# A change to a kernel

A Trainium2 kernel in raw Bass. Each change is traced through the code before it is run; then its result is given, and at the end why.

## The inputs

From the reference program:

~~~python
kernel_name = 'mk_macaron_d1_jaxref_r8_7b21a2'
_drawn_inputs = setup_inputs
def setup_inputs(seed: int=0):
    np.random.seed(seed)
    _w = jnp.asarray
    def _L0_attn_setup():
        import jax, jax.numpy as jnp
        import numpy as np
        HIDDEN = 256
        N_HEADS = 16
        N_KV_HEADS = 4
        HEAD_DIM = 128
        THETA = 10000.0
        MASK_NEG = -2.3819763e+38
        def apply_rotary_emb(x, theta=THETA):
            B, S, H, D = x.shape
            half = D // 2
            freqs = 1.0 / theta ** (jnp.arange(0, D, 2, dtype=jnp.float32) / D)
            ang = jnp.arange(S, dtype=jnp.float32)[:, None] * freqs[None, :]
            cos = jnp.cos(ang)[None, :, None, :]
            sin = jnp.sin(ang)[None, :, None, :]
            xf = x.astype(jnp.float32)
            x1, x2 = (xf[..., :half], xf[..., half:])
            real = x1 * cos - x2 * sin
            imag = x1 * sin + x2 * cos
            return jnp.concatenate([real, imag], axis=-1).astype(x.dtype)
        key = jax.random.key(seed)
        k1, k2, k3 = jax.random.split(key, 3)
        B, S = (2, 256)
        lim_qkv = 1.0 / np.sqrt(HIDDEN)
        lim_o = 1.0 / np.sqrt(N_HEADS * HEAD_DIM)
        x = jax.random.normal(k1, (B, S, HIDDEN), dtype=jnp.float32)
        Wqkv = jax.random.uniform(k2, (HIDDEN, (N_HEADS + 2 * N_KV_HEADS) * HEAD_DIM), minval=-lim_qkv, maxval=lim_qkv, dtype=jnp.float32)
        Wo = jax.random.uniform(k3, (N_HEADS * HEAD_DIM, HIDDEN), minval=-lim_o, maxval=lim_o, dtype=jnp.float32)
        return {'x': x, 'Wqkv': Wqkv, 'Wo': Wo}
    _L0_attn_in = _L0_attn_setup()
    def _L0_ffn_setup():
        import jax, jax.numpy as jnp
        import numpy as np
        B, T, D, F, E, K = (2, 128, 256, 96, 16, 2)
        key = jax.random.key(seed)
        k0, k1, k2, k3, k4 = jax.random.split(key, 5)
        scale = 0.02
        return {'x': jax.random.normal(k0, (B, T, D), dtype=jnp.float32), 'router_w': jax.random.normal(k1, (D, E), dtype=jnp.float32) * scale, 'gate_w': jax.random.normal(k2, (E, D, F), dtype=jnp.float32) * scale, 'up_w': jax.random.normal(k3, (E, D, F), dtype=jnp.float32) * scale, 'down_w': jax.random.normal(k4, (E, F, D), dtype=jnp.float32) * scale}
    _L0_ffn_in = _L0_ffn_setup()
    _d = {'L0_attn_x': _L0_attn_in['x'], 'L0_attn_Wqkv': _L0_attn_in['Wqkv'], 'L0_attn_Wo': _L0_attn_in['Wo'], 'L0_ffn_router_w': _L0_ffn_in['router_w'], 'L0_ffn_gate_w': _L0_ffn_in['gate_w'], 'L0_ffn_up_w': _L0_ffn_in['up_w'], 'L0_ffn_down_w': _L0_ffn_in['down_w']}
    _x0 = _d['L0_attn_x']
    _d['L0_attn_x'] = jax.random.normal(jax.random.fold_in(jax.random.key(seed), 1), (4, 512, 256), dtype=_x0.dtype)
    del _x0
    return _d
def setup_inputs(seed=0):
    import zlib
    import numpy as np
    out = dict(_drawn_inputs(seed))
    spreads = {}
    factors = {'L0_ffn_router_w': 8.0,
     'L0_ffn_gate_w': 7.789,
     'L0_ffn_up_w': 7.719,
     'L0_ffn_down_w': 7.69}
    for name, (base, spread) in spreads.items():
        noise = np.random.default_rng([zlib.crc32(name.encode()), seed]).standard_normal(out[name].shape)
        drawn = base * np.exp(spread * noise) if base else spread * noise
        out[name] = jnp.asarray(drawn.astype(out[name].dtype))
    for name, factor in factors.items():
        out[name] = (out[name] * factor).astype(out[name].dtype)
    return out
~~~

## The kernel

This version passes the check below. Parts that the changes do not touch are left out, as marked.

~~~python
from contextlib import ExitStack
import concourse.bass as bass
import numpy as np
from concourse import mybir
F32 = mybir.dt.float32
# ... lines 6 to 11 stand in the diff
P = 128
EPS = 1e-5
TOP = 3.4028234e38
class Pool:
    def __init__(self, z, p, n, b0, b1, tiles, halves):
        self.p, self.n, self.b0, self.b1, self.tiles, self.halves = p, n, b0, b1, tiles, halves
        self.nt = (b1 - b0) * z.T
        self.t0 = b0 * z.T
        self.nh = self.nt // 2
        self.pairs = 2 * self.nt * P
        self.tokens = n * z.N + self.t0
        self.ns = z.E - 1 + -(-(2 * self.nt * P - (z.E - 1)) // P)
        self.end = tiles + self.ns
class Sizes:
    def __init__(self, x, wqkv, wo, router, gate):
        self.B, self.S, self.D = x
        self.E, _, self.F = gate
        self.T = self.S // P
# ... lines 30 to 33 left out
        self.N = self.B * self.T
# ... lines 35 to 41 left out
def program(nc, A, z, ctx):
    B, S, D, E, F, T, K, G, KV, N = z.B, z.S, z.D, z.E, z.F, z.T, z.K, z.G, z.KV, z.N
    pools = []
    for n, b0, b1 in ((0, 0, 1), (0, 1, B), (1, 0, B - 1), (1, B - 1, B)):
        before = pools[-1] if pools else None
        pools.append(Pool(z, len(pools), n, b0, b1, before.end if before else 0,
                          before.halves + before.nh if before else 0))
    MT = max(q.nt for q in pools)
    NFIRST = pools[1].end
    def sb(name, shape, dt, at=ctx):
        return at.enter_context(nc.sbuf_tensor("sb_" + name, shape, dt))
    def sem(name):
        return ctx.enter_context(nc.semaphore(name))
# ... lines 55 to 59 left out
    def routing(at, name):
        nt = MT if name == "C" else N
        return {
            "L": sb("L" + name, [P, MT * E], F32, at),
            "cf": sb("cf" + name, [P, K * E + E + 1], F32, at),
            "stats": sb("fstats" + name, [P, nt, 6], F32, at),
            "mv": sb("fmv" + name, [P, 5, nt], F32, at),
            "rs": sb("frs" + name, [P, 4, nt], F32, at),
            "lm": sb("lm" + name, [P, 5 if name == "C" else 7, MT], F32, at),
# ... lines 69 to 71 left out
            "lg": sb("lg" + name, [P, 3, MT * E], F32, at),
            "mb": sb("mb" + name, [P, 2, MT * E], BF16, at),
            "cb": sb("cb" + name, [P, 2 * P + MT * E + T * E], BF16, at),
            "ex": sb("ex" + name, [P, 7, E], F32, at),
            "exi": sb("exi" + name, [P, 2, E], I32, at),
            "pf": sb("pf" + name, [P, 2, MT], F32, at),
# ... lines 78 to 80 left out
    RW = D + 1
    with ExitStack() as own:
        sb("wF_below", [P, 40, 512], F32, own)
        lxC = sb("lxC", [P, 1, 512], F32, own)
        C = routing(own, "C")
# ... lines 86 to 93 left out
    wgt = sb("wgt", [P, N], F32)
# ... lines 95 to 100 left out
    mv = sb("mv", [P, 5, T], F32)
    rs = sb("rs", [P, 4, T], F32)
# ... lines 103 to 117 left out
    rinv = sb("rinv", [P, 4, G], F32)
    ps = ctx.enter_context(nc.psum_tensor("ps", [P, 8, 512], F32))
    xs = [nc.dram_tensor(f"xs{n}", (pools[n].pairs + P, RW), F32) for n in range(2)]
# ... lines 121 to 126 stand in the diff
    zero_set = sem("zero_set")
    zero_out = [sem(f"zero_out{n}") for n in range(2)]
    w_hi = sem("w_hi")
# ... lines 130 to 136 left out
    stat_step = sem("stat_step")
# ... lines 138 to 140 left out
    xn_done = [sem(f"xn_done{p}") for p in range(4)]
# ... lines 142 to 144 left out
    logit_done = sem("logit_done")
    lcopy_done = sem("lcopy_done")
    gap_done = sem("gap_done")
# ... lines 148 to 151 left out
    to_done = sem("to_done")
# ... lines 153 to 155 left out
    weight_done = sem("weight_done")
    first_in = [sem(f"first_in{r}") for r in range(FR)]
    second_set = sem("second_set")
    scattered = [sem(f"scattered{p}") for p in range(4)]
    xg_in = [sem(f"xg_in{r}") for r in range(XR)]
    xt_ps = sem("xt_ps")
# ... lines 162 to 168 left out
    y_evac = sem("y_evac")
    y_out = [sem(f"y_out{r}") for r in range(RING)]
    acc_in = [sem(f"acc_in{t}") for t in range(N)]
# ... lines 172 to 198 left out
    SBANK, TBANK, OBANK, WBANK, JBANK = 0, 3, 5, 6, 7
# ... lines 200 to 210 left out
    KCOL, VCOL, VALUES = G, G + 1, G + 2
# ... lines 212 to 254 left out
    def group_order(engine, g, table=None, first=False):
# ... lines 256 to 327 left out
        at = (col % 2) * D + k * P
# ... lines 329 to 331 left out
        at = (hq % 2) * D
# ... lines 333 to 335 left out
        at = (EVEN, ODD)[n] + 3
# ... lines 337 to 352 left out
    def tile_at(q, s):
# ... lines 354 to 356 left out
        flat, base = ((wF_flat, 20 * 512), (wA_flat, 27 * 512))[q.n]
        return flat[:, base + r * RW:base + (r + 1) * RW]
    def rows_of(q):
        if q.p == 2:
            return rowC[:]
        flat, at = (wF_flat, 24 * 512 + q.t0 * RW) if q.n == 0 else (wA_flat, 24 * 512)
        return flat[:, at:at + q.nt * RW].rearrange("p (j c) -> p j c", c=RW)
    def row(q, j):
        return rows_of(q)[:, j, 0:D]
    def a0_row(t):
        return xf[:].rearrange("p k s -> p (k s)")[:, t * D:(t + 1) * D]
# ... lines 368 to 380 stand in the diff
        return per_token(q, "lm", (5 if q.p == 0 else 3) + i)
    def onehot(q, i):
# ... lines 383 to 389 stand in the diff
    def upper(q):
        return ROUTE[q.p]["cb"][:, 0:P]
    def ones(q):
        return ROUTE[q.p]["cb"][:, P:2 * P]
    def resets(q):
        at = 2 * P if q.nt == MT else 2 * P + MT * E
        return ROUTE[q.p]["cb"][:, at:at + q.nt * E]
    def lx(q, h):
# ... lines 398 to 416 stand in the diff
        return ps[:, rank_bank(q), 2 * MT * E:2 * MT * E + E]
    def copies(q, h):
        return (1, 2, 3 + h, 3 + pools[2].nh)[q.p]
    def x_at(s):
        return ps[:, XBANKS[s % 2], 0:K * P]
# ... lines 422 to 438 left out
    def spread(items, extra, start=0.0, end=1.0):
        items = list(items)
        L = len(items)
        at = [int(L * (start + (end - start) * j / max(len(extra), 1))) for j in range(len(extra))]
# ... lines 443 to 448 left out
    def turn_of(engine, b):
# ... lines 450 to 468 left out
                    items = spread(items, [("power", 0, 2 * B)], 0.8, 0.85)
            out += items
# ... lines 471 to 477 stand in the diff
        "act": {0: [(0, 0.4, range(0, 8))], 1: [(0.13, 0.28, range(12, 16))]},
        "dve": {0: [(0.73, 0.74, range(0, 2)), (0.87, 0.89, range(2, 4)), (0.92, 0.98, range(4, 6))], 1: [(0.48, 0.86, range(12, 19))], 2: [(0.17, 0.51, range(20, 23))]},
# ... lines 480 to 495 left out
    def third_bank(h):
        g, i, j = LOGIT_AFTER[h]
        return TBANK + (tiles_before(g * T + i) + j + 1) % 2
# ... lines 499 to 501 left out
    def third_pool(engine, g, items):
        due = [(int(len(items) * (start + (end - start) * j / len(steps))), n)
               for start, end, steps in SHARES[engine].get(g, []) for j, n in enumerate(steps)]
        out, after = [], AFTER[engine].get(g, {})
        for at, (what, k, n) in enumerate(items):
            out += [("third", 0, step) for place, step in due if place == at]
            out.append((what, k, n))
            step = after.get(f"{what},{k - (g or KV) * T},{n}")
# ... lines 510 to 519 left out
    def steps(n):
        first, second = pools[2 * n:2 * n + 2]
# ... lines 522 to 529 left out
        at = 36 * 512 + (s % RING) * D
# ... lines 531 to 573 left out
    def _(sp):
        def router_constants(q):
            sp.dma_start(ROUTE[q.p]["cf"][:], A["cf"]).then_inc(cf_in, 16)
        def rank_constants(q):
            sp.dma_start(ROUTE[q.p]["cb"][:], A["cb"]).then_inc(cb_in, 16)
# ... lines 579 to 653 left out
    def _(act):
# ... lines 655 to 663 left out
        def normalise(q, j):
            mv_q, rs_q = ROUTE[q.p]["mv"][:, 4], ROUTE[q.p]["rs"][:, 1]
            t = q.t0 + j
            if q.p < 2:
                act.wait_ge(ln_done, 1)
                at = t
            elif j < early.shape[2]:
                act.wait_ge(ln_done, 1 + j // T + 1)
                mv_q, rs_q, at = early[:, 0], early[:, 1], j
            else:
                act.wait_ge(ln_done, B)
                at = j - early.shape[2]
            if q.p == 2:
                act.wait_ge(proj_done, projected(0 if j < EARLY_ROWS else 1))
            nc.scalar.activation(row(q, j), x[:, t // T, t % T], ACT.Identity, bias=mv_q[:, at:at + 1],
                                 scale=rs_q[:, at:at + 1]).then_inc(xn_done[q.p], 1)
        def lx_copy(q, h):
            at = q.halves + h
            act.wait_ge(lt_done, at + 1)
            if at >= 2:
                act.wait_ge(logit_done, at if q.p == 2 else at - 1)
            nc.scalar.activation(lx(q, h), ps[:, lx_bank(q, h)], ACT.Copy).then_inc(lx_done, 1)
# ... lines 686 to 734 left out
        def ax_part(b, kk, n):
            act.wait_ge(proj_done, n + 1)
            nc.scalar.activation(xh_at(kk), ps[:, JBANK], ACT.Copy).then_inc(proj_act, 1)
        def task(b, k, col, counts=None):
            c = counts_of(b, k, col, counts)
            bank = bank_of_task(k, c)
# ... lines 741 to 744 left out
            if col == VCOL:
                act.wait_ge(rope_sum, c[1] - slot_left(col))
                nc.scalar.activation(ropeB[:, rope_slot(col)], ps[:, bank], ACT.Copy).then_inc(proj_act, 1)
                return
            if col == VALUES:
                if k >= 0:
                    act.wait_ge(pv_done, b * PB + max(tiles_before(g * T - T), 1))
                nc.scalar.activation(v_at(g, 0), ps[:, bank], ACT.Copy).then_inc(proj_act, 1)
# ... lines 753 to 760 left out
            nc.scalar.activation(ropeB[HP:P, slot], ps[0:HP, bank], ACT.Copy, scale=scale).then_inc(proj_act, 1)
        def rope_hi(b, k, col, counts=None):
# ... lines 763 to 768 left out
            first, dst, part = (first_k(g), k_at(g, 0), slice(0, S)) if col == KCOL else \
# ... lines 770 to 772 left out
        def exp(b, k, h):
# ... lines 774 to 776 left out
            own = prob[k % 2][:, h, 0:(i + 1) * P]
            nc.scalar.activation(own, own, ACT.Exp, scale=-1.0, bias=nmax[:, k % 2, h:h + 1],
                                 accum_out=ssum[:, k % 2, h:h + 1]).then_inc(exp_done, 1)
        def pt_his(b, k, j):
# ... lines 781 to 785 left out
            nc.scalar.activation(pT_at(tb, 0), ps[:, TBANK + tb % 2], ACT.Copy).then_inc(pt_hi, 1)
        def a_his(b, k):
# ... lines 788 to 790 left out
            nc.scalar.activation(a_at(k, 0), ps[:, OBANK], ACT.Copy).then_inc(a_hi, 1)
# ... lines 792 to 819 left out
        for h in range(pools[0].nh):
            lx_copy(pools[0], h)
        for j in range(4):
            normalise(pools[1], j)
        gap_tanh(pools[0])
# ... lines 825 to 834 stand in the diff
        for b in range(B - 1):
            do(b, turn_of("act", b))
        do(B - 1, tail_of("act"))
        experts(1)
    @block.vector
    def _(dve):
        def link(ins):
            ins.then_inc(stat_step, 1)
            chain["n"] += 1
            dve.wait_ge(stat_step, chain["n"])
        def step(ins):
            ins.then_inc(stat_step, 1)
            chain["n"] += 1
        def settle():
            dve.wait_ge(stat_step, chain["n"])
# ... lines 850 to 860 left out
        def rsqrt_start(m, q):
            v, y = q[:, 0], q[:, 1]
            settle()
            nc.vector.scalar_tensor_tensor(q[:, 0], m[:, 3], 1.0 / D, m[:, 4], ALU.mult, ALU.add).then_inc(var_done, 1)
            chain["norms"] += 1
        def rsqrt_step(q):
            v, y, a, b2 = q[:, 0], q[:, 1], q[:, 2], q[:, 3]
            dve.wait_ge(power_done, chain["norms"])
            link(nc.vector.tensor_tensor(a, y, y, ALU.mult))
            link(nc.vector.scalar_tensor_tensor(b2, a, -0.5, v, ALU.mult, ALU.mult))
            link(nc.vector.scalar_tensor_tensor(y, b2, 1.5, y, ALU.add, ALU.mult))
        def normalise(b, t0, done):
            for t in (t0, t0 + 1):
# ... lines 874 to 883 stand in the diff
            nc.vector.scalar_tensor_tensor(m[:, 4], m[:, 0], -1.0, q[:, 1], ALU.mult, ALU.mult).then_inc(ln_done, 1)
        def rows(q, first, last):
            r = ROUTE[q.p]
            if q.p == 3:
# ... lines 888 to 935 stand in the diff
        def places(q, part):
            r = ROUTE[q.p]
            te, end, base, scratch, count, first, back = (r["ex"][:, i] for i in range(7))
            place = r["L"][:, 0:q.nt * E]
            if part == 0:
# ... lines 941 to 943 left out
                link(nc.vector.tensor_tensor(first, end, count, ALU.subtract))
            elif part == 1:
                nc.vector.scalar_tensor_tensor(
                    place.rearrange("p (e t) -> p e t", e=E),
                    first.rearrange("p (e o) -> p e o", o=1).broadcast_to([P, E, q.nt]), 1.0,
                    ranks_at(q).rearrange("p (e t) -> p e t", e=E), ALU.mult, ALU.add).then_inc(rank_read, 1)
# ... lines 950 to 970 stand in the diff
                link(nc.vector.scalar_tensor_tensor(r["cnt"][:, 1:2], slot_index(q), float(P), r["cnt"][:, 1:2], ALU.mult,
# ... lines 972 to 985 stand in the diff
            tanh = gap(q, 1)
            step(nc.vector.tensor_scalar(row_weights(q), tanh, 0.25, 0.25, ALU.mult, ALU.add))
            nc.vector.tensor_scalar(wgt[:, q.t0:q.t0 + q.nt], tanh, -0.25, 0.25, ALU.mult, ALU.add)\
              .then_inc(weight_done, 1)
            settle()
        def weights_low(u):
            hi, rest, raw = unit(u)
            dve.wait_ge(w_hi, u + 1)
            nc.vector.tensor_tensor(rest, raw, hi.bitcast(F32), ALU.subtract).then_inc(w_lo, 1)
        def h(s):
            dve.wait_ge(silu_done, s + 1)
            nc.vector.tensor_tensor(sg[:, s % 2], sg[:, s % 2], gu_ps(s)[:, F:2 * F], ALU.mult).then_inc(h_done, 1)
        def evacuate(q, s):
# ... lines 999 to 1001 left out
            nc.vector.tensor_scalar(yo(s), y_at(s), tile_at(q, s)[:, D:D + 1], None, ALU.mult).then_inc(y_evac, 1)
        def first_norm(i):
# ... lines 1004 to 1011 left out
            if i in (21, 22):
                for t in range(2 * (i - 21), 2 * (i - 20)):
                    ins = nc.vector.tensor_scalar(a0_row(t), x[:, 0, t], mv[:, 0, t:t + 1], rs[:, 1, t:t + 1],
                                                  ALU.subtract, ALU.mult)
                ins.then_inc(axn_done, 1)
# ... lines 1017 to 1030 left out
        def last_pool(i):
# ... lines 1032 to 1038 left out
            elif i == 3:
                rsqrt_start(m, s)
                rsqrt_step(s)
# ... lines 1042 to 1048 stand in the diff
            elif i == 18:
                shares(q)
                places(q, 0)
            elif 19 <= i < 23:
                places(q, i - 18)
        def experts(n):
            for q, i, at in steps(n):
# ... lines 1056 to 1062 left out
                    x_add(B - 1, UB - 1, 3)
                    dve.wait_ge(xadd_done, G * UB * B)
                if has_tile(n, at - 2):
# ... lines 1066 to 1073 stand in the diff
                elif q.p == 2:
                    last_pool(i)
                elif q.p == 3 and ADD_FROM <= i:
                    gather_add(i - ADD_FROM)
        def gather_add(j):
# ... lines 1079 to 1083 left out
            nc.vector.tensor_tensor(xs_t, xs_t, gathered(j), ALU.add).then_inc(gadd_done, 1)
        def third(n):
# ... lines 1086 to 1113 left out
        def early_norm(b, n):
# ... lines 1115 to 1125 left out
            else:
                own = slice(b * T, (b + 1) * T)
                nc.vector.scalar_tensor_tensor(early[:, 0, own], mv[:, 0], -1.0, rs[:, 1], ALU.mult, ALU.mult)
                nc.vector.tensor_copy(early[:, 1, own], rs[:, 1]).then_inc(ln_done, 1)
        def task(b, k, col, counts=None):
            c = counts_of(b, k, col, counts)
            g = k // T + 1
            bank = bank_of_task(k, c)
# ... lines 1134 to 1138 left out
            if col == VALUES:
                dve.wait_ge(proj_act, c[0] + 1)
                nc.vector.tensor_tensor(v_at(g, 1), ps[:, bank], v_at(g, 0).bitcast(F32), ALU.subtract).then_inc(proj_dve, 1)
# ... lines 1142 to 1146 left out
            nc.vector.scalar_tensor_tensor(xf[:, rope_slot(col)], ps[:, bank], 1.0 if col == KCOL else SCALE, cos[:],
                                           ALU.mult, ALU.mult).then_inc(proj_dve, 1)
# ... lines 1149 to 1154 left out
        def maximum(b, k, h):
# ... lines 1156 to 1164 left out
            parts = added.shape[1]
# ... lines 1166 to 1169 left out
        def pt_los(b, k, j):
# ... lines 1171 to 1173 left out
            nc.vector.tensor_tensor(pT_at(tb, 1), ps[:, TBANK + tb % 2], pT_at(tb, 0).bitcast(F32), ALU.subtract).then_inc(pt_lo, 1)
# ... lines 1175 to 1179 left out
        def a_los(b, k):
            dve.wait_ge(a_hi, b * UB + k + 1)
            nc.vector.tensor_tensor(a_at(k, 1), ps[:, OBANK], a_at(k, 0).bitcast(F32), ALU.subtract).then_inc(a_lo, 1)
        def x_add(b, k, h):
# ... lines 1184 to 1190 left out
            nc.vector.scalar_tensor_tensor(x[:, b, i], ps[:, wo_bank(b, k, h // 2), at:at + D], rinv[:, k % 4, h:h + 1],
                                           x[:, b, i], ALU.mult, ALU.add).then_inc(xadd_done, 1)
# ... lines 1193 to 1229 left out
        def sort_norm(q):
# ... lines 1231 to 1237 left out
            if q.p == 0:
                rsqrt_step(s)
                rows(q, 0, T)
        def second_norm():
            m, s = (O[name][:, :, T:N] for name in ("mv", "rs"))
            rsqrt_step(s)
# ... lines 1244 to 1259 stand in the diff
            places(pools[1], part)
        experts(0)
        do(0, head_of("dve"))
# ... lines 1263 to 1269 left out
    def _(pool):
        def power(n, r):
            pool.wait_ge(var_done, n + 1)
            nc.gpsimd.tensor_tensor(r[:, 1], r[:, 0], exponent[:, 0:r.shape[2]], ALU.pow).then_inc(power_done, 1)
        def place_of(q, k, t):
# ... lines 1275 to 1289 stand in the diff
                nc.gpsimd.indirect_dma_start(out=xs[q.p][:], out_offset=place_of(q, 0, n), in_=rows_of(q)[:, n],
# ... lines 1291 to 1301 stand in the diff
            if j == gathers_of(q)[0]:
                pool.wait_ge(pos_done, q.p + 1)
                for r in range(RING):
                    pool.wait_ge(y_out[r], stored(last_in(r, q.end)))
            where = bass.IndirectOffsetOnAxis(ap=pos[:, k, t:t + 1], axis=0)
            if n == 1:
                if q.p == 2:
                    pool.wait_ge(y_evac, pools[3].tiles + min(j + 1, pools[3].ns - 1))
                if j >= GR:
                    pool.wait_ge(gadd_done, j - GR + 1)
                nc.gpsimd.indirect_dma_start(out=gathered(j), out_offset=None, in_=ys[q.p][:],
                                             in_offset=where).then_inc(gat_in[j % GR], 16)
# ... lines 1314 to 1316 left out
            nc.gpsimd.indirect_dma_start(out=x[:, t // T, t % T], out_offset=None, in_=ys[q.p][:], in_offset=where,
                                         compute_op=ALU.add).then_inc(acc_in[t], 16)
        def rope(b, k, col, counts=None):
# ... lines 1320 to 1324 left out
            nc.gpsimd.tensor_tensor(ropeB[:, slot], ropeB[:, slot], sin[:], ALU.mult).then_inc(rope_mul, 1)
            pool.wait_ge(rope_mul, c[1] + 1)
            pool.wait_ge(proj_dve, c[2] + 1)
            nc.gpsimd.tensor_tensor(xf[:, slot], xf[:, slot], ropeB[:, slot], ALU.add).then_inc(rope_sum, 1)
# ... lines 1329 to 1336 left out
        def do(b, items):
            for what, k, n in items:
# ... lines 1339 to 1346 left out
                elif what == "third":
                    scatter(pools[2], n)
        nc.gpsimd.memset(exponent[:], -0.5).then_inc(exponent_set, 1)
        pool.wait_ge(exponent_set, 1)
# ... lines 1351 to 1358 stand in the diff
        pool.wait_ge(tab_in, 32)
        for r in range(G + 1):
            rope(0, -1, FIRST[r], counts=first_counts(r))
# ... lines 1362 to 1372 left out
    def _(pe):
        def mm(out, lhsT, rhs, start, stop):
            return nc.tensor.matmul(out, lhsT, rhs, start=start, stop=stop)
# ... lines 1376 to 1382 stand in the diff
                pe.wait_ge(lx_done, at)
            elif at >= 2:
                pe.wait_ge(lx_done, at - 1)
            for t in range(2):
                for k in range(K):
                    ins = nc.tensor.transpose(ps[:, lx_bank(q, h), (t * K + k) * P:(t * K + k + 1) * P],
                                              row(q, 2 * h + t)[:, k * P:(k + 1) * P], ident[:])
            ins.then_inc(lt_done, 1)
        def logits(q, h):
# ... lines 1392 to 1395 left out
            for t in range(2):
                for k in range(K):
                    columns = router_w(q, k).rearrange("p (o e) -> p o e", o=1).broadcast_to([P, P // E, E])
                    ins = mm(logits_of(q, h, t), lx(q, h)[:, (t * K + k) * P:(t * K + k + 1) * P], columns,
                             k == 0, k == K - 1)
            ins.then_inc(logit_done, 1)
            if q.p == 2:
                third["logits"] = copies(q, h)
        def ranks(q):
# ... lines 1405 to 1414 left out
            mm(counts_at(q), ones(q), by_tile[:, :, q.nt - 1], True, True).then_inc(rank_done, 1)
        def expert_of(q, s):
            return nc.values_load(tab[s:s + 1, q.p:q.p + 1], engines=[mybir.EngineType.PE], min_val=0, max_val=E - 1,
                                  skip_runtime_bounds_check_because="the table holds the least of E - 1 and a count")
        def tile_transposes(q, s):
            pe.wait_ge(xg_in[s % XR], loaded(s))
            for k in range(K):
                ins = nc.tensor.transpose(x_at(s)[:, k * P:(k + 1) * P], tile_at(q, s)[:, k * P:(k + 1) * P], ident[:])
# ... lines 1423 to 1429 stand in the diff
                         k == 0, k == K - 1)
            ins.then_inc(gu_done, 1)
        def h_transpose(s):
            pe.wait_ge(h_done, s + 1)
            nc.tensor.transpose(h_at(s), sg[:, s % 2], ident[:]).then_inc(ht_ps, 1)
        def down(q, s, e):
# ... lines 1436 to 1438 left out
            if s >= 1:
                pe.wait_ge(y_evac, s)
            mm(y_at(s), hT[0:F, s % 2], dn_w(q.n, e * D, D), True, True).then_inc(y_ps, 1)
        def beside(q, i):
            if q.p == 1 and i - q.ns in BESIDE["pe"]:
                do(0, BESIDE["pe"][i - q.ns])
            elif q.p == 1 and i == 23:
                pe.wait_ge(axn_done, 2)
                for kk in range(K):
                    for t in range(T):
                        ins = nc.tensor.transpose(ps[:, A0BANKS[kk], t * P:(t + 1) * P],
                                                  a0_row(t)[:, kk * P:(kk + 1) * P], ident[:])
                ins.then_inc(a0T_done, 1)
# ... lines 1452 to 1494 left out
        def ax_transposes(b, kk, c):
# ... lines 1496 to 1498 left out
            for t in range(T):
                ins = nc.tensor.transpose(ps[:, JBANK, t * P:(t + 1) * P], work[:, t * D + kk * P:t * D + (kk + 1) * P], ident[:])
            ins.then_inc(proj_done, 1)
        def task(b, k, col, counts=None):
# ... lines 1503 to 1506 left out
            bank = bank_of_task(k, c)
            g = (k // T + 1) % KV
            if col == VALUES:
                pe.wait_ge(proj_act, c[0])
                for t in range(T):
                    ins = nc.tensor.transpose(ps[:, bank, t * P:(t + 1) * P], ropeB[:, rope_slot(VCOL), t * P:(t + 1) * P],
                                              ident[:])
            else:
                o = ps[:, bank]
                for kk in range(K):
                    mm(o, qkv_w(g, col, kk, 0), xh_at(kk), kk == 0, False)
                    mm(o, qkv_w(g, col, kk, 1), xh_at(kk), False, False)
                    ins = mm(o, qkv_w(g, col, kk, 0), xl_at(kk), False, kk == K - 1)
            ins.then_inc(proj_done, 1)
# ... lines 1521 to 1537 left out
        def prob_transposes(b, k, j):
# ... lines 1539 to 1541 left out
            if third["logits"]:
                pe.wait_ge(lcopy_done, third["logits"])
            if third["ranks"]:
                pe.wait_ge(rank_read, third["ranks"])
            for h in range(G):
                if j == 0:
                    pe.wait_ge(exp_done, b * UB * G + k * G + h + 1)
                ins = nc.tensor.transpose(ps[:, TBANK + tb % 2, h * P:(h + 1) * P], prob[k % 2][:, h, j * P:(j + 1) * P],
                                          ident[:])
            ins.then_inc(pt_done, 1)
# ... lines 1552 to 1566 left out
        def project(b, k, half):
            g = (k // T) % KV
            pe.wait_ge(a_lo, b * UB + k + 1)
            if b == 0 and k == 0 and half == 0:
                pe.wait_ge(y_evac, NFIRST)
# ... lines 1572 to 1580 left out
            for h in (2 * half, 2 * half + 1):
                o = ps[:, wo_bank(b, k, half), (h % 2) * D:(h % 2) * D + D]
                rows = slice(h * P, (h + 1) * P)
                mm(o, a_at(k, 0)[:, rows], wo_w(g, h, 0), True, False)
                mm(o, a_at(k, 0)[:, rows], wo_w(g, h, 1), False, False)
                ins = mm(o, a_at(k, 1)[:, rows], wo_w(g, h, 0), False, True)
            ins.then_inc(wo_done, 1)
# ... lines 1588 to 1629 left out
def layouts(L0_attn_x, L0_attn_Wqkv, L0_attn_Wo, L0_ffn_router_w, L0_ffn_gate_w, L0_ffn_up_w, L0_ffn_down_w):
# ... lines 1631 to 1635 left out
    B, S, D, T, K, H, KV, G, E, F, N = z.B, z.S, z.D, z.T, z.K, z.H, z.KV, z.G, z.E, z.F, z.N
# ... lines 1637 to 1641 left out
    half = P // 2
    freqs = (f(1.0) / f(10000.0) ** (np.arange(0, P, 2, dtype=f) / f(P))).astype(f)
    ang = np.arange(S, dtype=f)[None, :] * freqs[:, None]
# ... lines 1645 to 1658 stand in the diff
                  .reshape(P, 2, 2 * P).astype(bf),
        "cos": np.concatenate([np.cos(ang), np.cos(ang)]).astype(f),
        "sin": np.concatenate([-np.sin(ang), np.sin(ang)]).astype(f),
# ... lines 1662 to 1674 left out
~~~

## The check

Each version is built for the chip and then run in the instruction-level simulator with its race detector on. The run must end, and the outputs must be finite and agree with the reference within bounds. A version can fail by a data race, a semaphore race, a deadlock, NaN or inf, wrong values, a read of memory that it has not written, or a refusal by the build. The simulator fills memory that was never written with NaN and refuses most reads of bytes that still belong to an earlier tile.

## Change 1, to the kernel above

~~~diff
--- before.py
+++ after.py
@@ -6,6 +6,7 @@
 F32R = mybir.dt.float32r
 BF16 = mybir.dt.bfloat16
 I32 = mybir.dt.int32
+U32 = mybir.dt.uint32
 ALU = mybir.AluOpType
 ACT = mybir.ActivationFunctionType
 AX_X = mybir.AxisListType.X
@@ -121,6 +122,7 @@
     xs += [xs[1], xs[0]]
     ys = [nc.dram_tensor(f"ys{q.p}", (q.ns * P, D), F32) for q in pools]
     RING, XR, FR, GR = 8, 10, 4, 16
+    PART_ROWS = [q.nt // 2 for q in pools[0:2] for _ in range(2)]
     w_in = [sem(f"w_in{n}") for n in range(2)]
     raw_in = [sem(f"raw_in{u}") for u in range(z.UA)]
     x_in = [sem(f"x_in{b}") for b in range(B)]
@@ -368,13 +370,22 @@
     def zeros():
         return wA_flat[:, 24 * 512:24 * 512 + RW]
     ROUTE = [O, O, C, O]
+    def logit_row(q, t):
+        if q.p == 2:
+            return ROUTE[q.p]["L"][:, t * E:(t + 1) * E]
+        return ps[:, logit_bank(q, t // 2), t * E:(t + 1) * E]
+    def top_value(q, t):
+        return ROUTE[q.p]["lg"][:, 0, 8 * t:8 * t + 8]
+    def top_index(q, t):
+        return ROUTE[q.p]["lg"][:, 0, 8 * MT + 8 * t:8 * MT + 8 * t + 8].bitcast(U32)
+    def value_of(q, k):
+        return ROUTE[q.p]["lg"][:, 0, 0:8 * q.nt].rearrange("p (t c) -> p t c", c=8)[:, :, k]
+    def index_of(q, k):
+        return ROUTE[q.p]["lg"][:, 0, 8 * MT:8 * MT + 8 * q.nt].bitcast(U32).rearrange("p (t c) -> p t c", c=8)[:, :, k]
     def plane(q, i):
-        flat = ROUTE[q.p]["L"][:] if i == 0 else ROUTE[q.p]["lg"][:, i - 1]
-        return flat[:, span(q)[0] * E:span(q)[1] * E].rearrange("p (t e) -> p t e", e=E)
+        return ROUTE[q.p]["lg"][:, i - 1, 0:q.nt * E].rearrange("p (e t) -> p e t", e=E)
     def per_token(q, name, i):
-        return ROUTE[q.p][name][:, i, span(q)[0]:span(q)[1]]
-    def span(q):
-        return 0, q.nt
+        return ROUTE[q.p][name][:, i, 0:q.nt]
     def row_weights(q):
         return rows_of(q)[:, :, D:D + 1].rearrange("p j o -> p (j o)")
     def gap(q, i):
@@ -383,7 +394,7 @@
         return ROUTE[q.p]["mb"][:, i, 0:q.nt * E]
     def router_w(q, k):
         return ROUTE[q.p]["cf"][:, k * E:(k + 1) * E]
-    def falling(q):
+    def rising(q):
         return ROUTE[q.p]["cf"][:, K * E:(K + 1) * E]
     def slot_index(q):
         return ROUTE[q.p]["cf"][:, (K + 1) * E:(K + 1) * E + 1]
@@ -398,19 +409,20 @@
         return lxC[:, 0] if q.p == 2 else wF_raw[:, 34 + (q.halves + h) % 2]
     XBANKS, GUBANKS, HBANK, YBANK, LXBANKS, A0BANKS = (0, 1), (3, 4), 2, 6, (7, 6), (JBANK, OBANK)
     LOGBANKS = (2, 5, None, 5)
+    FIRST_HALVES, ACT_ROWS = 4, 8
     def rank_bank(q):
         return third_bank(RANKS) if q.p == 2 else LOGBANKS[q.p]
     def lx_bank(q, h):
         return LXBANKS[(q.halves + h) % 2] if q.n == 0 else third_bank(h) if q.p == 2 else JBANK
-    def logits_at(q, h, halves=1):
+    def logit_bank(q, h):
         if q.p == 2:
-            return ps[:, third_bank(h), 0:2 * E]
-        bank = GUBANKS[1] if q.p == 1 else LOGBANKS[q.p]
-        return ps[:, bank, 2 * h * E:2 * (h + halves) * E]
+            return third_bank(h)
+        return GUBANKS[h < FIRST_HALVES] if q.p == 1 else LOGBANKS[q.p]
+    def logits_at(q, h):
+        return ps[:, logit_bank(q, h), 0:2 * E]
     def logits_of(q, h, t):
-        bank = third_bank(h) if q.p == 2 else GUBANKS[1] if q.p == 1 else LOGBANKS[q.p]
         at = t * E if q.p == 2 else (2 * h + t) * E
-        return ps[:, bank, at:at + P].rearrange("p (o e) -> p o e", e=E)
+        return ps[:, logit_bank(q, h), at:at + P].rearrange("p (o e) -> p o e", e=E)
     def ranks_at(q):
         return ps[:, rank_bank(q), MT * E:MT * E + q.nt * E]
     def counts_at(q):
@@ -471,7 +483,6 @@
         return out
     SECOND = 3
     RESULTS_LEFT = 20
-    LEAD, PACED = 9, 13
     EARLY_ROWS = 8
     SHARES = {
         "pe": {},
@@ -825,10 +836,11 @@
         lx_copy(pools[1], 0)
         for j in (4, 5):
             normalise(pools[1], j)
-        for h in range(1, pools[1].nh):
+        lx_copy(pools[1], 1)
+        for j in (6, 7):
+            normalise(pools[1], j)
+        for h in range(2, pools[1].nh):
             lx_copy(pools[1], h)
-            for j in range(2 * h + 4, min(2 * h + 6, pools[1].nt)):
-                normalise(pools[1], j)
         gap_tanh(pools[1])
         experts(0)
         do(0, head_of("act"))
@@ -874,10 +886,6 @@
                 ins = nc.vector.tensor_scalar(work[:, t * D:(t + 1) * D], x[:, b, t], mv[:, 0, t:t + 1], rs[:, 1, t:t + 1],
                                               ALU.subtract, ALU.mult)
             ins.then_inc(done, 1)
-        def over_e(a):
-            return a.rearrange("p (t o) -> p t o", o=1).broadcast_to([P, N, E])
-        def over_t(a):
-            return a.rearrange("p (e o) -> p e o", o=1).broadcast_to([P, E, N])
         def turned(a):
             return a.rearrange("p e t -> p t e")
         def rsqrt_end(m, q):
@@ -888,48 +896,49 @@
                 dve.wait_ge(wo_done, (G // 2) * B * UB)
             for j in range(first, last):
                 t = q.t0 + j
-                nc.vector.tensor_scalar(row(q, j), x[:, t // T, t % T], r["mv"][:, 0, j:j + 1], r["rs"][:, 1, j:j + 1],
-                                        ALU.subtract, ALU.mult).then_inc(xn_done[q.p], 1)
+                at = t if q.p == 1 else j
+                nc.vector.tensor_scalar(row(q, j), x[:, t // T, t % T], r["mv"][:, 0, at:at + 1], r["rs"][:, 1, at:at + 1],
+                                        ALU.subtract, ALU.mult).then_inc(xn_done[0 if q.p == 1 else q.p], 1)
         def lcopy(q, h):
-            halves = 1 if q.p == 2 else q.nh
-            dve.wait_ge(logit_done, q.halves + h + halves)
-            nc.vector.tensor_copy(ROUTE[q.p]["L"][:, 2 * h * E:2 * (h + halves) * E], logits_at(q, h, halves))\
-              .then_inc(lcopy_done, 1)
-        def over_e(q, a):
-            return a.rearrange("p (t o) -> p t o", o=1).broadcast_to([P, a.shape[1], E])
-        def pick_top(q, m):
-            link(nc.vector.tensor_reduce(per_token(q, "lm", m), plane(q, 0), AX_X, ALU.max))
-            link(nc.vector.tensor_tensor(plane(q, 1), plane(q, 0), over_e(q, per_token(q, "lm", m)), ALU.is_ge))
-        def pick_first(q):
-            rev = falling(q).rearrange("p (o e) -> p o e", o=1).broadcast_to([P, plane(q, 1).shape[1], E])
-            link(nc.vector.tensor_tensor(plane(q, 1), plane(q, 1), rev, ALU.mult))
-            link(nc.vector.tensor_reduce(per_token(q, "lm", 2), plane(q, 1), AX_X, ALU.max))
-        def pick_out(q, k):
-            link(nc.vector.tensor_tensor(plane(q, 2 + k), plane(q, 1), over_e(q, per_token(q, "lm", 2)), ALU.is_ge))
+            dve.wait_ge(logit_done, q.halves + h + 1)
+            nc.vector.tensor_copy(ROUTE[q.p]["L"][:, 2 * h * E:2 * (h + 1) * E], logits_at(q, h)).then_inc(lcopy_done, 1)
+        def find_top(q, first, last):
+            if q.p == 2:
+                dve.wait_ge(lcopy_done, copies(q, last // 2 - 1))
+            else:
+                dve.wait_ge(logit_done, q.halves + last // 2)
+            for t in range(first, last):
+                step(nc.vector.max(top_value(q, t), logit_row(q, t)))
+            settle()
+            for t in range(first, last):
+                ins = nc.vector.max_index(top_index(q, t), top_value(q, t), logit_row(q, t))
+                if q.p != 2 and t == q.nt - 1:
+                    ins.then_inc(lcopy_done, 1)
+                    dve.wait_ge(lcopy_done, copies(q, 0))
+                else:
+                    step(ins)
+        def pick(q, k):
+            a = rising(q).rearrange("p (e o) -> p e o", o=1).broadcast_to([P, E, q.nt])
+            b = index_of(q, k).rearrange("p (o t) -> p o t", o=1).broadcast_to([P, E, q.nt])
+            step(nc.vector.tensor_tensor(plane(q, 2 + k), a, b, ALU.is_equal))
         def route(q, part):
-            if part == 0:
-                dve.wait_ge(lcopy_done, copies(q, span(q)[1] // 2 - 1))
+            if part < 3:
+                third = -(-q.nt // 6) * 2
+                find_top(q, min(part * third, q.nt), min((part + 1) * third, q.nt))
+            elif part == 3:
+                settle()
+                nc.vector.tensor_tensor(gap(q, 0), value_of(q, 1), value_of(q, 0), ALU.subtract).then_inc(gap_done, 1)
+            elif part == 4:
                 dve.wait_ge(cf_in, 16 * (1 if q.p < 2 else q.p))
-                pick_top(q, 0)
-            elif part == 1:
-                pick_first(q)
-            elif part == 2:
-                pick_out(q, 0)
-                link(nc.vector.scalar_tensor_tensor(plane(q, 0), plane(q, 2), -3.0e38, plane(q, 0), ALU.mult, ALU.add))
-            elif part == 3:
-                pick_top(q, 1)
-            elif part == 4:
-                pick_first(q)
+                pick(q, 0)
             elif part == 5:
-                pick_out(q, 1)
-                ins = nc.vector.tensor_tensor(gap(q, 0), per_token(q, "lm", 1), per_token(q, "lm", 0), ALU.subtract)
-                if span(q)[1] == q.nt:
-                    ins.then_inc(gap_done, 1)
+                pick(q, 1)
             else:
                 if q.p == 1:
                     dve.wait_ge(rank_done, 1)
                 dve.wait_ge(cb_in, 16 * (1 if q.p < 2 else q.p))
-                link(nc.vector.tensor_tensor(onehot(q, 0).rearrange("p (e t) -> p t e", e=E), plane(q, 2), plane(q, 3),
+                settle()
+                link(nc.vector.tensor_tensor(onehot(q, 0).rearrange("p (e t) -> p e t", e=E), plane(q, 2), plane(q, 3),
                                              ALU.add))
                 nc.vector.tensor_tensor_scan(onehot(q, 1), resets(q), onehot(q, 0), 0.0, ALU.mult, ALU.add)\
                   .then_inc(onehot_done, 1)
@@ -950,21 +959,32 @@
                 dve.wait_ge(rank_read, q.p + 1)
             elif part == 2:
                 for k in range(2):
-                    link(nc.vector.tensor_tensor(plane(q, 1), plane(q, 2 + k), place.rearrange("p (e t) -> p t e", e=E),
+                    link(nc.vector.tensor_tensor(plane(q, 1), plane(q, 2 + k), place.rearrange("p (e t) -> p e t", e=E),
                                                  ALU.mult))
-                    link(nc.vector.tensor_reduce(per_token(q, "pf", k), plane(q, 1), AX_X, ALU.add))
+                    link(nc.vector.tensor_reduce(per_token(q, "pf", k), turned(plane(q, 1)), AX_X, ALU.add))
                 at = 0 if q.p == 2 else q.t0
                 nc.vector.tensor_copy(r["to"][:, :, at:at + q.nt], r["pf"][:, :, 0:q.nt]).then_inc(to_done, 1)
             elif part == 3:
+                for piece in range(3):
+                    tables(q, piece)
+            else:
+                for k in range(2):
+                    move(q, k)
+        def tables(q, piece):
+            r = ROUTE[q.p]
+            te, end, base, scratch, count, first, back = (r["ex"][:, i] for i in range(7))
+            if piece == 0:
                 link(nc.vector.tensor_scalar(r["exi"][:, 0], count, float(P - 1), None, ALU.add))
                 link(nc.vector.tensor_scalar(r["exi"][:, 1], r["exi"][:, 0], 7, None, ALU.logical_shift_right))
                 link(nc.vector.tensor_copy(te, r["exi"][:, 1]))
                 link(nc.vector.tensor_tensor_scan(end, te, te, 0.0, ALU.add, ALU.max))
+            elif piece == 1:
                 link(nc.vector.tensor_tensor(base, end, te, ALU.subtract))
                 link(nc.vector.tensor_scalar(scratch, end, slot_index(q), None, ALU.is_le))
                 link(nc.vector.tensor_reduce(r["cnt"][:, 0:1], scratch, AX_X, ALU.add))
                 nc.vector.tensor_scalar(tab[:, q.p:q.p + 1], r["cnt"][:, 0:1], float(E - 1), None, ALU.min)\
                   .then_inc(tab_done, 1)
+            else:
                 link(nc.vector.scalar_tensor_tensor(back, base, -float(P), first, ALU.mult, ALU.add))
                 link(nc.vector.scalar_tensor_tensor(scratch, base, slot_index(q), back, ALU.is_le, ALU.mult))
                 link(nc.vector.tensor_reduce(r["cnt"][:, 1:2], scratch, AX_X, ALU.min))
@@ -972,14 +992,14 @@
                                                     ALU.add))
                 nc.vector.tensor_scalar(begin[:, q.p:q.p + 1], r["cnt"][:, 1:2], float(q.pairs), None, ALU.min)\
                   .then_inc(begin_done, 1)
-            else:
-                for k in range(2):
-                    moved = per_token(q, "lm", 2)
-                    link(nc.vector.tensor_tensor(plane(q, 1), plane(q, 2 + k),
-                                                 back.rearrange("p (o e) -> p o e", o=1).broadcast_to([P, q.nt, E]),
-                                                 ALU.mult))
-                    link(nc.vector.tensor_reduce(moved, plane(q, 1), AX_X, ALU.add))
-                    link(nc.vector.tensor_tensor(r["pf"][:, k, 0:q.nt], r["pf"][:, k, 0:q.nt], moved, ALU.subtract))
+        def move(q, k):
+            r = ROUTE[q.p]
+            back, moved = r["ex"][:, 6], per_token(q, "lm", 2)
+            link(nc.vector.tensor_tensor(plane(q, 1), plane(q, 2 + k),
+                                         back.rearrange("p (e o) -> p e o", o=1).broadcast_to([P, E, q.nt]), ALU.mult))
+            link(nc.vector.tensor_reduce(moved, turned(plane(q, 1)), AX_X, ALU.add))
+            link(nc.vector.tensor_tensor(r["pf"][:, k, 0:q.nt], r["pf"][:, k, 0:q.nt], moved, ALU.subtract))
+            if k == 1:
                 nc.vector.tensor_copy(pos[:, :, q.t0:q.t0 + q.nt], r["pf"][:, :, 0:q.nt]).then_inc(pos_done, 1)
         def shares(q):
             dve.wait_ge(gtanh_done, q.p + 1)
@@ -1042,7 +1062,6 @@
             elif i in (4, 5):
                 rows(q, 2 * (i - 4), 2 * (i - 3))
             elif i == 10:
-                lcopy(q, 0)
                 route(q, 0)
             elif 11 <= i < 17:
                 route(q, i - 10)
@@ -1066,8 +1085,10 @@
                     evacuate(pool_of(at - 2), at - 2)
                 if n == 0 and split_at(at - 1) is not None:
                     weights_low(split_at(at - 1))
-                if q.p == 0 and i in (2, 4):
-                    places(pools[1], 3 + (i == 4))
+                if q.p == 0 and i in (3, 5, 7):
+                    tables(pools[1], (i - 3) // 2)
+                elif q.p == 0 and i in (9, 11):
+                    move(pools[1], (i - 9) // 2)
                 if q.p == 1:
                     first_norm(i)
                     do(0, BESIDE["dve"].get(i - q.ns, []))
@@ -1244,16 +1265,21 @@
             rsqrt_end(m, s)
         sort_norm(pools[0])
         sort_norm(pools[1])
-        lcopy(pools[0], 0)
-        for part in range(7):
-            if part == 3:
-                second_norm()
+        route(pools[0], 0)
+        route(pools[0], 1)
+        route(pools[0], 3)
+        second_norm()
+        for part in (4, 5, 6):
             route(pools[0], part)
         shares(pools[0])
-        for part in range(5):
+        for part in range(3):
             places(pools[0], part)
-        lcopy(pools[1], 0)
-        for part in range(7):
+        rows(pools[1], ACT_ROWS, pools[1].nt)
+        for part in (3, 4):
+            places(pools[0], part)
+        find_top(pools[1], 0, 2 * FIRST_HALVES)
+        find_top(pools[1], 2 * FIRST_HALVES, pools[1].nt)
+        for part in (3, 4, 5, 6):
             route(pools[1], part)
         shares(pools[1])
         for part in range(3):
@@ -1275,15 +1301,12 @@
             t += 0 if q.p == 2 else q.t0
             return bass.IndirectOffsetOnAxis(ap=ROUTE[q.p]["to"][:, k, t:t + 1], axis=0)
         def scatter(q, n):
-            at = q.tokens + n
+            at = q.tokens - N + n
             if n == 0:
                 pool.wait_ge(weight_done, q.p + 1)
                 pool.wait_ge(to_done, q.p + 1)
-                if q.n == 1:
-                    pool.wait_ge(xt_ps, NFIRST)
+                pool.wait_ge(xt_ps, NFIRST)
                 pool.wait_ge(xn_done[q.p], q.nt)
-            if q.p == 1 and 2 * n > LEAD:
-                pool.wait_ge(y_evac, min(2 * n - LEAD, PACED))
             if q.p == 3 and n > 0:
                 pool.wait_ge(y_evac, q.tiles - RESULTS_LEFT + n)
             if n < q.nt:
@@ -1291,11 +1314,31 @@
                                              in_offset=None).then_inc(first_in[at % FR], 16)
             if n >= SECOND:
                 t, was = n - SECOND, at - SECOND
-                pool.wait_ge(first_in[was % FR], 16 * (was // FR + 1))
+                pool.wait_ge(first_in[was % FR], 16 * (PART_ROWS[was % FR] + was // FR + 1))
                 nc.gpsimd.tensor_copy(rows_of(q)[:, t, D:D + 1], wgt[:, q.t0 + t:q.t0 + t + 1]).then_inc(second_set, 1)
-                pool.wait_ge(second_set, was + 1)
+                pool.wait_ge(second_set, len(PART_ROWS) + was + 1)
                 nc.gpsimd.indirect_dma_start(out=xs[q.p][:], out_offset=place_of(q, 1, t), in_=rows_of(q)[:, t],
                                              in_offset=None).then_inc(scattered[q.p], 16)
+        def scatter_parts(q):
+            parts = (range(0, q.nt // 2), range(q.nt // 2, q.nt))
+            pool.wait_ge(to_done, q.p + 1)
+            pool.wait_ge(weight_done, q.p + 1)
+            for part, rows in enumerate(parts):
+                for t in rows:
+                    if q.p == 1 and t >= ACT_ROWS:
+                        pool.wait_ge(xn_done[0], pools[0].nt + t - ACT_ROWS + 1)
+                    else:
+                        pool.wait_ge(xn_done[q.p], t + 1)
+                    nc.gpsimd.indirect_dma_start(out=xs[q.p][:], out_offset=place_of(q, 0, t), in_=rows_of(q)[:, t],
+                                                 in_offset=None).then_inc(first_in[2 * q.p + part], 16)
+            for part, rows in enumerate(parts):
+                pool.wait_ge(first_in[2 * q.p + part], 16 * len(rows))
+                own = slice(rows.start, rows.stop)
+                nc.gpsimd.tensor_copy(row_weights(q)[:, own], wgt[:, q.t0 + rows.start:q.t0 + rows.stop]).then_inc(second_set, 1)
+                pool.wait_ge(second_set, 2 * q.p + part + 1)
+                for t in rows:
+                    nc.gpsimd.indirect_dma_start(out=xs[q.p][:], out_offset=place_of(q, 1, t), in_=rows_of(q)[:, t],
+                                                 in_offset=None).then_inc(scattered[q.p], 16)
         def gather(n, j):
             t, k = pair(n, j)
             q = next(q for q in pools if q.n == n and j in gathers_of(q))
@@ -1351,8 +1394,7 @@
         power(*NORMS[0])
         power(*NORMS[1])
         for q in pools[0:2]:
-            for n in range(q.nt + SECOND):
-                scatter(q, n)
+            scatter_parts(q)
         for j in gathers_of(pools[0]):
             gather(0, j)
         power(*NORMS[2])
@@ -1376,7 +1418,10 @@
         third = {"logits": 0, "ranks": 0}
         def logit_transposes(q, h):
             at = q.halves + h
-            pe.wait_ge(xn_done[q.p], 2 * h + 2)
+            if q.p == 1 and 2 * h >= ACT_ROWS:
+                pe.wait_ge(xn_done[0], pools[0].nt + 2 * h + 2 - ACT_ROWS)
+            else:
+                pe.wait_ge(xn_done[q.p], 2 * h + 2)
             if q.p == 2:
                 pe.wait_ge(pt_lo, third_tile(h))
             elif q.p == 3:
@@ -1423,7 +1468,7 @@
             ins.then_inc(xt_ps, 1)
         def gate_up(q, s, e):
             pe.wait_ge(xt_done, s + 1)
-            if s == 1:
+            if s == 0:
                 pe.wait_ge(lcopy_done, copies(pools[1], 0))
             for k in range(K):
                 ins = mm(gu_ps(s)[:, 0:2 * F], xT[:, s % 2, k * P:(k + 1) * P], gu_w(q.n, e * z.GU + k * 2 * F, 2 * F),
@@ -1645,14 +1690,14 @@
     long, short = np.ones((P, E, (B - 1) * T), f), np.ones((P, E, T), f)
     long[:, :, 0] = short[:, :, 0] = 0
     router = rw.reshape(K, P, E).transpose(1, 0, 2).reshape(P, K * E)
-    falling = np.tile(np.arange(E, 0, -1, dtype=f), (P, 1))
+    rising = np.tile(np.arange(E, dtype=f), (P, 1))
     triangle, ones = np.triu(np.ones((P, P), f), k=1), np.ones((P, P), f)
     return z, {
         "x": np.ascontiguousarray(x.reshape(B, T, P, D).transpose(0, 2, 1, 3)),
         "wgu": np.ascontiguousarray(gu),
         "wdn": np.ascontiguousarray(dw.transpose(1, 0, 2).reshape(F, E * D)),
         "wattn": np.ascontiguousarray(np.concatenate([qkv, won])),
-        "cf": np.concatenate([router, falling, np.arange(P, dtype=f)[:, None]], axis=1),
+        "cf": np.concatenate([router, rising, np.arange(P, dtype=f)[:, None]], axis=1),
         "cb": np.concatenate([triangle, ones, long.reshape(P, -1), short.reshape(P, -1)], axis=1).astype(bf),
         "ident": np.eye(P, dtype=f),
         "mask": np.concatenate([np.zeros((P, 3 * P), f), np.triu(np.full((P, P), 2.3819763e38, f), k=1)], 1)
~~~

### Trace

1. Hunks in order.
 - `U32` is added.
 - `PART_ROWS` counts the rows per `first_in` semaphore.
 - `logit_row`, `top_value`, `top_index`, `value_of`, `index_of` are views of PSUM, `L` and `lg` plane 0. `plane` turns from (t e) to (e t) and leaves `L`; `span` goes.
 - `falling` becomes `rising`.
 - `logit_bank` splits pool 1's logits over banks 4 and 3. `FIRST_HALVES=4`, `ACT_ROWS=8`. `LEAD`, `PACED` go.
 - ACT normalises pool 1 rows 0–7 only; DVE takes rows 8–11 and counts them on `xn_done[0]`.
 - `find_top`, `pick` replace the compare chain. `places` is split into `tables` and `move`, both spread over pool 0's steps.
 - `last_pool` loses its `lcopy`. The DVE prologue is reordered.
 - Pool: `scatter_parts`, new counts in `scatter`.
 - PE: `logit_transposes` waits and `gate_up` at `s == 0`. The host table is renamed and now holds 0..15.

2. Sizes. B=4, T=4, N=16, E=16, K=2. Pools have nt 4, 12, 12, 4; t0 0, 4, 0, 12; halves 0, 2, 8, 14; nh 2, 6, 6, 2. MT=12, and pool 0 has 15+8=23 tiles, pool 1 has 39, so NFIRST=62.

3. Do the `first_in` counts add up? `PART_ROWS`=[2,2,6,6]. `scatter_parts` increments `first_in[2*q.p+part]` and waits `16 * len(rows)`, the full sum, so no partial total of DMAs in flight can meet it. Pool 2 then has `at = 16-16+n`, and its first trip on semaphore 0 waits 16*(2+0+1)=48, after 32 from pool 0. On semaphore 2, was=2 gives 16*(6+1)=112. Pool 3 starts at at=12: was=12 waits 16*(2+3+1)=96 on semaphore 0, matching 2+3+1 increments. `second_set` has 4 part increments, then `4+was+1`. Closed.

4. Is a row's weight column overwritten while its first DMA still reads it? The Pool `tensor_copy` on `row_weights(q)[:,own]` follows the full wait for that part, and the second DMAs follow `pool.wait_ge(second_set, 2*q.p+part+1)`: values 1, 2, 3, 4. The pending first DMAs of the other part read other rows. Closed.

5. `xn_done`. DVE `rows(p0,0,T)` brings `xn_done[0]` to 4, and `rows(p1,8,12)` to 8. PE for h=4 waits 4+10-8=6 (rows 8, 9), for h=5 waits 8. Pool for t=8 waits 5, for t=11 waits 8. Rows 0–7 sit on `xn_done[1]`; h=3 waits 8, the last ACT increment. One engine increments each. Closed by those lines; left-out waiters cannot be read.

6. DVE rows use `at = t`, 12..15 for the last four, and O's `mv`, `rs` are N=16 wide. `second_norm` has run `rsqrt_step`, whose final `link` orders `rs` plane 1 before these reads. `rsqrt_end`'s unlinked output is `m[:,4]`, not read here. Closed.

7. Can ACT stall? It does `lx_copy` h=0 after rows 0–3, rows 4, 5, `lx_copy` h=1, rows 6, 7, then h=2..5. Halves 2 and 3 use rows 4–7, already done; halves 4 and 5 need DVE rows 8–11. DVE issues those after `places(p0,2)`, and `places(p0,1)` reads the ranks. A cycle would need PE to place pool 1's halves 4 and 5 before `ranks(p0)`. PE's top-level order is left out, so this stays undecided.

8. `find_top` data. `lg` plane 0 is 192 wide: values at 0..95, indices at 96..191, so twelve tokens fit exactly. The input row has 16 values, the output 8. `max` reads one PSUM tensor. `max_index` reads PSUM and SBUF; the Trainium skill lists the match-and-find pair as exempt from the one-PSUM-input limit anyway. All `max` steps are settled before `max_index`, as the skill requires for a same-engine read after write. The last `max_index` waits on `lcopy_done` at 1, 2 or 9; pool 2's `lcopy` fills 3..8. Closed.

9. Are values or indices destroyed before use? `plane(q,1)` aliases plane 0 and is written only in `places` part 2 and `move`. Part 3 settles and forms `gap`; `pick` reads indices into planes 2 and 3; part 6 settles before using them. O is shared, but `places(p0,4)` ends before `find_top(p1)`, with linked operations. Pool 1's `move` at i=9 and 11 comes before pool 3 writes O. Closed.

10. Shapes. `pick` compares an [P,E,nt] broadcast of 0..15 with broadcast uint32 indices; small integers convert exactly. `onehot`, `place`, `ranks_at` and `resets` are all (e t), the order of the new planes. The reduces use `turned`, which makes e innermost. `back` broadcasts over t. Index 0..15 matches `rising`. Closed.

11. `tables` pieces run at i=3, 5, 7, all after `places(p1,2)`, and `back` is linked before `move`. `places` parts 3 and 4 still call the same work for the other pools. Closed.

12. Pool 1 logit banks. `GUBANKS[h < 4]` is bank 4 for h=0..3 and bank 3 for h=4, 5. DVE's first `find_top` waits `logit_done` 6 and reads bank 4 while PE may write bank 3. `gate_up` now waits `lcopy_done` 2 at s=0, before either gate bank can be reused. DVE reaches that increment before `experts(0)`, so no cycle there. Closed.

13. Pool 0 shares bank 2. `route(p0,0)` takes t=0, 1 after `logit_done >= 1`, while half 1 writes the same bank at columns 32..175. Is that a conflict? The bytes are disjoint from columns 0..31, so there is no overwrite. The skill warns that two engines in one bank and quadrant at once collide, even at different columns. No printed wait orders half 1 before this read. The window is short: half 1 is 4 matmuls, and DVE comes to it after `sort_norm(pools[1])`, whose body is left out. Pool 3 has the same pattern on bank 5 at i=10, while its PE place is left out. Real overlap is possible but not shown. This is the main exposure.

14. `scatter` for n=1 waits `xt_ps >= 62` before reusing xs1, and the removed pacing on `y_evac` ordered no bytes. Part by part, pool 0's first DMAs and weight copies precede its second DMAs, which raise `scattered[0]`. The load's wait is left out. Nothing new is shown here.

15. Weighing. Counts, layouts, aliases and pool 1's banks close. The riskiest new access is pool 0's half-by-half PSUM read: disjoint bytes, protected for its own data by `dve.wait_ge(logit_done, q.halves + last // 2)`, but with a possible bank collision. The PE order of step 7 is a smaller risk. A pass is more likely than not, with a PSUM conflict as the leading alternative.

Verdict before the run: it passes the check (chance of passing: 62 in 100).

### Result

The version failed with a data race.

~~~text
PsumBankConflict: PSUM bank conflict (core 0): DVE READ(ps) and the earlier PE WRITE(ps) both use PSUM bank 2, partitions 0-31, and nothing orders them: the earlier instruction is PE instruction #16 and engine DVE is only synchronized with PE instructions through #12.
Prior Instruction I-10032 :  PE Matmult out=[dt.float32@ps_set+1072:[[4096, 128], [1, 128]]] in=[dt.float32@sb_cfO_set+16:[[49, 128], [0, 8], [1, 16]], dt.float32@sb_wF_raw_set+18304:[[20480, 128], [1, 128]]] start_tensor_calc=False stop_tensor_calc=True tile_size=(128, 128) tile_position=(0, 0)  update:S[logit_done]++1
Current Instruction I-4568 : DVE Max wait:S[logit_done]>=1 out=[dt.float32@sb_lgO_set:[[576, 128], [1, 8]]] in=[dt.float32@ps_set+1024:[[4096, 128], [1, 16]]]  update:S[stat_step]++1
~~~

## Trying a fix

Step 13 found it: DVE `Max` passes at `logit_done` 1, synchronized through PE #12, while PE matmul #16 writes half 1 in bank 2. Pool 3 repeats the short wait in bank 5. Pool 0 needs `logit_done` through `q.nh`, and pool 3 gets the same wait; pool 1's bank split needs no change.

~~~diff
--- before.py
+++ after.py
@@ -907,5 +907,5 @@
                 dve.wait_ge(lcopy_done, copies(q, last // 2 - 1))
             else:
-                dve.wait_ge(logit_done, q.halves + last // 2)
+                dve.wait_ge(logit_done, q.halves + (last // 2 if q.p == 1 else q.nh))
             for t in range(first, last):
                 step(nc.vector.max(top_value(q, t), logit_row(q, t)))
~~~

DVE now waits for `logit_done` 2 in pool 0 and 16 in pool 3, so every logit matmul into banks 2 and 5 precedes the reads. The replaced `lcopy` waited for those same counts, so the wait itself should add no cycle. Pool 1 keeps 6 and 8. The fault may have hidden a PE ordering cycle around `ranks(pools[0])`, or a race on left-out lines; a pass remains more likely. Chance of passing: 77 in 100.

The patched version passed the check.

The run confirms that with the longer wait the check finds no conflict, and that no cycle or race was hidden behind it; the patched version was not run on a chip. The patch cures the fault: every half's matmuls in a shared bank are now ordered before the first `max`. It gives up the overlap of the first half's search with the second half's logits. Pool 3's part was not tested alone.

## Why change 1 failed

The deciding rule is the one on the Trainium skill's PSUM page: guard by bank and quadrant, not by address, so disjoint columns do not excuse a missing order. Before the change, `lcopy` supplied that order with `dve.wait_ge(logit_done, q.halves + h + halves)`, where `halves` was `q.nh` for these pools.

A chip can be harmed: the skill reports `PSUM_COLLISION` and mostly wrong reads even at disjoint columns whenever the accesses overlap. Whether they would overlap here is not run.

The trace in hindsight. Step 13 found the pair and wrote "No printed wait orders half 1 before this read." It then weighed it by time ("The window is short") and called overlap "possible but not shown". The race detector asks for ordering, not for overlap, so the missing wait already decided the case.

Step 15 carried the error on, naming `dve.wait_ge(logit_done, q.halves + last // 2)` as protection "for its own data", though the cited page guards the bank.

Step 13's pool 3 case on bank 5 had the same short wait (15 of 16); the patched version lengthens it. It was never reported. The order that step 7 left undecided is unchanged in the patched version, which ran to the end in the simulator, so the feared cycle does not arise there. The sizes in step 2 and the counts in step 3 recount correctly.

To carry over. When a whole-bank PSUM read is split into smaller reads with lower semaphore thresholds, check that every matmul into that bank and quadrant, not only one into the columns read, is ordered either before the read or after the read. A missing order there is a finding however short the window.
